# A change to a kernel

A Trainium2 kernel in raw Bass. Each change is traced through the code before it is run; then its result is given, and at the end why.

## The inputs

The reference program's inputs, by name, type and shape:

~~~text
x: float32 [3125, 256]
src: int32 [50000]
dst: int32 [50000]
edge_type_16: int32 [50000]
edge_type_8: int32 [50000]
edge_weight: float32 [50000]
node_type_4: int32 [3125]
L0_gnn_task_embedding: float32 [256]
L0_gnn_edge_emb: float32 [16, 256]
L0_gnn_msg_W: float32 [256, 256]
L0_gnn_msg_b: float32 [256]
L0_gnn_att_W1: float32 [1024, 256]
L0_gnn_att_b1: float32 [256]
L0_gnn_att_W2: float32 [256, 1]
L0_gnn_att_b2: float32 [1]
L0_gnn_edge_scale: float32 []
L0_gnn_ma_W1: float32 [256, 512]
L0_gnn_ma_b1: float32 [512]
L0_gnn_ma_W2: float32 [512, 512]
L0_gnn_ma_b2: float32 [512]
L0_gnn_up_W1: float32 [512, 256]
L0_gnn_up_b1: float32 [256]
L0_gnn_up_W2: float32 [256, 256]
L0_gnn_up_b2: float32 [256]
L0_gnn_ua_W1: float32 [256, 512]
L0_gnn_ua_b1: float32 [512]
L0_gnn_ua_W2: float32 [512, 512]
L0_gnn_ua_b2: float32 [512]
L0_gnn_ln_g: float32 [256]
L0_gnn_ln_b: float32 [256]
L1_gnn_k_linears: float32 [4, 256, 256]
L1_gnn_q_linears: float32 [4, 256, 256]
L1_gnn_v_linears: float32 [4, 256, 256]
L1_gnn_a_linears: float32 [4, 256, 256]
L1_gnn_relation_att: float32 [8, 4, 64, 64]
L1_gnn_relation_msg: float32 [8, 4, 64, 64]
L1_gnn_relation_pri: float32 [8, 4]
L1_gnn_skip: float32 [4]
L2_gnn_W: float32 [8, 256, 64]
L2_gnn_a: float32 [8, 128]
L2_gnn_Wo: float32 [512, 256]
L2_gnn_bo: float32 [256]
L3_gnn_weight: float32 [8, 8192]
~~~

## The kernel

This version passes the check below. Parts that the changes do not touch are left out, as marked.

~~~python
from contextlib import ExitStack
import concourse.bass as bass
from concourse import mybir
F32 = mybir.dt.float32
I32 = mybir.dt.int32
BF16 = mybir.dt.bfloat16
U16 = mybir.dt.uint16
ALU = mybir.AluOpType
ACT = mybir.ActivationFunctionType
AX_X = mybir.AxisListType.X
P = 128
N = 3125
# ... lines 13 to 15 left out
D = 256
KD = D // P
E = 50000
ET = 16
NR = 8
# ... lines 21 to 27 left out
LANES = 8
HALVES = 2
TURN = LANES * HALVES
NCH = -(-(-(-(E + NT * (P - 1)) // P)) // TURN) * TURN
TL = 5
BANK = 512
REC = 8
R_SRC, R_REL, R_DST, R_TYPE, R_W, R_KEY = range(6)
GRP_T = 8
GRP_H = 4
CG = 4
CP = NCH // CG
BIG = 1e30
EPS = 1e-5
assert NT % TL == 0
class At:
    def __init__(self, i, phase, halves, lane, lanes):
        self.i, self.phase, self.half, self.lane = i, phase, phase % halves, lane
        self.item = i * (lanes * halves) + (phase * lanes + lane)
        self.back = phase // halves
    def turns(self, per, plus):
        return self.i * per + (self.back * per + plus)
class Steps:
    def __init__(self, b, name, lanes, halves=1, skewed=False, last_first=False):
        self.last_first = last_first
        if lanes == TL:
            before, b.node_steps = b.node_steps, self
            self.lane = before.lane if before else [b.sem(f"node_lane{j}") for j in range(lanes)]
# ... lines 56 to 59 left out
    def add(self, engine, run, after=None, apart=False, side=False, early=False):
        self.list.append((engine, self.n, run, after, apart, side, early))
        self.n += not side
        return self.n
    def reached(self, at, n):
        return at.i * (self.n * self.halves) + (self.base + self.n * at.phase + n + 1)
    def open_lanes(self, name, eng):
        if name == self.list[0][0]:
            for lane in self.lane:
                eng.sem_inc(lane, 1)
# ... lines 70 to 77 left out
    def queue(self, name, eng, i, phases=(0, 1, -1)):
# ... lines 79 to 82 left out
        for half in range(self.halves):
            for k in range(n_steps):
                for engine, n, run, after, apart, side, early in (reversed(self.list) if self.last_first else self.list):
                    for j, lane in enumerate(self.lane):
                        phase = half - (k < lag[j])
                        now = k - lag[j] + (n_steps if k < lag[j] else 0)
                        if engine != name or n != now + side or phase not in phases:
                            continue
# ... lines 91 to 94 left out
                        if apart:
                            eng.sem_inc(self.ticks, 1)
# ... lines 97 to 99 left out
class Build:
    def __init__(self, nc, ins, out, ctx):
        self.nc, self.ins, self.out, self.ctx = nc, ins, out, ctx
        sb = self.sb
        self.ticks, self.node_steps = self.sem("ticks"), None
        self.arrived = [[self.sem(f"rows{h}{j}") for j in range(LANES)] for h in range(HALVES)]
# ... lines 106 to 112 stand in the diff
        self.iota = sb("iota", [P, P])
        self.iota_b = sb("iota_b", [P, P], BF16)
# ... lines 115 to 118 left out
        self.ps = self.ctx.enter_context(nc.psum_tensor("ps", [P, 8, BANK], F32))
    def sb(self, name, shape, dt=F32, ctx=None):
        return (ctx or self.ctx).enter_context(self.nc.sbuf_tensor(name, shape, dt))
    def sem(self, name):
        return self.ctx.enter_context(self.nc.semaphore(name))
# ... lines 124 to 130 left out
    def turned(self, lane, n=P):
        return self.ps[0:n, lane, 0:P // 2].bitcast(BF16)
# ... lines 133 to 148 left out
BLK = 16
# ... lines 150 to 152 left out
        sb = lambda n, s, d=F32: b.sb(n, s, d, ctx)
# ... lines 154 to 157 left out
        self.before, self.above = sb("before_p", [P, P], BF16), sb("above", [P, P])
        self.part_f, self.total = b.part_f, sb("total", [P, NT])
# ... lines 160 to 163 left out
        sb = lambda n, s, d=F32: b.sb(n, s, d, self.ctx)
        self.rows = sb("rows", [P, RC], I32)
        self.turn = sb("turn", [P, 2, BLK, 2, NT], BF16)
        flat, at = spare.rearrange("p a n -> p (a n)"), 2 * BLK * 2 * NT
# ... lines 168 to 178 left out
def lo_one_hots(e, b, r, blk):
    n, c0 = columns_of(blk), blk * BLK
    return e.tensor_tensor(r.lo_hot[:, blk % 2, 0:n, :], b.iota_b[:, :].unsqueeze(1).to_broadcast([P, n, P]),
                           r.lo_b[:, c0:c0 + n].unsqueeze(2).to_broadcast([P, n, P]), ALU.is_equal)
def sort_edges(b, r, load_more):
    nc, ins, ps = b.nc, b.ins, b.ps
# ... lines 185 to 187 left out
    with ExitStack() as own, nc.Block() as block:
        sb = lambda n, s, d=F32: b.sb(n, s, d, own)
# ... lines 190 to 205 left out
        def _(e):
# ... lines 207 to 214 left out
            for j, s in enumerate(b.stored):
                t0, t1 = j * TL, min(j * TL + NT // TL, NT - 1)
# ... lines 217 to 243 left out
        def _(e):
# ... lines 245 to 292 left out
            H = ps[:, 4, 0:BLK * NT].rearrange("d (j t) -> d t j", j=BLK)
# ... lines 294 to 341 left out
class Ranking:
    def __init__(self, b, r):
        self.b, self.r = b, r
        sem = lambda n: b.sem(f"rank_{n}")
# ... lines 346 to 353 left out
    def sync(self, e):
        r = self.r
        for blk in range(N_BLK):
            n, c0 = columns_of(blk), blk * BLK
# ... lines 358 to 395 left out
    def vector(self, e):
        b, r = self.b, self.r
        def choose(blk):
            n, c0, h = columns_of(blk), blk * BLK, blk % 2
# ... lines 400 to 427 left out
        for blk in range(N_BLK):
            n, c0, h = columns_of(blk), blk * BLK, blk % 2
# ... lines 430 to 482 left out
def node_pass(b, steps, before={}, after={}):
# ... lines 484 to 510 left out
    nc, ins, ps = b.nc, b.ins, b.ps
    steps = Steps(b, "film", 1)
    ld = b.sem("film_loaded")
    sb = lambda n, s, d=F32: b.sb(n, s, d, own)
# ... lines 515 to 554 left out
        for m, (out, add) in enumerate(((r0_t, msg_c), (ce_t, att_c))):
# ... lines 556 to 604 left out
def turn_tile(b, steps, xt, x_t, engine="scalar"):
    def turn(e, at):
        for k in range(KD):
            last = e.transpose(b.ps[:, at.lane, k * P:(k + 1) * P], xt(at)[:, k * P:(k + 1) * P], b.ident[:, :])
        return last
# ... lines 610 to 615 left out
class SlotRows:
    def __init__(self, b, own):
# ... lines 618 to 620 left out
        self.turned, self.kept, self.stored = (b.sem(f"slots_{n}") for n in ("turned", "kept", "stored"))
    def tensor(self, e):
# ... lines 623 to 628 left out
        last.then_inc(self.turned, 1)
    def vector(self, e):
        e.wait_ge(self.turned, 1)
        for bank, kept in ((5, self.kept_rows[0]), (6, self.kept_rows[1])):
            e.tensor_copy(kept[:, :, :], self.b.ps[0:CP, bank, :].rearrange("c (g q) -> c g q", g=CG)).then_inc(self.kept, 1)
    def sync(self, e):
        for n, (dram, kept) in enumerate(((self.dst, self.kept_rows[0]), (self.kind, self.kept_rows[1]))):
            e.wait_ge(self.kept, n + 1)
            e.dma_start(dram.rearrange("(g p) q -> p g q", g=CG), kept[:, :, :]).then_inc(self.stored, 16)
        e.wait_ge(self.stored, 32)
class Messages:
    RING = LANES * HALVES
    FETCH = (0, 1)
    AHEAD = 2 * GRP_H
    PAIRS = NCH // 2
    def __init__(self, b, own, acc, table, parts, w, slot_rows):
        sem, sb = (lambda n: b.sem(f"edge0_{n}")), (lambda n, s, d=F32: b.sb(f"{n}0", s, d, own))
        self.b, self.acc, self.table, self.parts, self.w, self.slot_rows = b, acc, table, parts, w, slot_rows
        self.arrived = [s for half in b.arrived for s in half]
        self.before = b.past
        b.past += -(-NCH // self.RING)
        self.rows = sb("rows_in", [P, self.RING, 2 * D + ET])
        self.dst_row, self.type_row = sb("dst_row", [P, 2, GRP_T, P], BF16), sb("type_row", [3 * ET, 2, GRP_T, P], BF16)
        self.hot_t, self.kind_t = sb("hot_t", [P, 2, GRP_T, P], BF16), sb("kind_t", [3 * ET, 2, GRP_T, P], BF16)
# ... lines 653 to 665 stand in the diff
    def sync(self, e):
        for g in range(NCH // GRP_T):
            if g >= 2:
                e.wait_ge(self.hot_t_made, 2 * (g - 1))
            for t, dram, parts in ((self.dst_row, self.slot_rows.dst, P), (self.type_row, self.slot_rows.kind, 3 * ET)):
                e.dma_start(t[:, g % 2, :, :].rearrange("p c q -> p (c q)"),
                            on_all(dram[g * GRP_T:(g + 1) * GRP_T, :].rearrange("c q -> (c q)"), parts)).then_inc(self.row_in[g % 2], 16)
    def scalar(self, e):
        b, w = self.b, self.w
        for t in range(self.PAIRS + 2):
            if t < self.PAIRS:
                e.wait_ge(self.joined, t + 1)
                e.activation(self.z[:, t % 3, :, :], self.z[:, t % 3, :, :], ACT.Gelu).then_inc(self.active, 1)
            if t < 2:
                continue
            g = (t - 2) // 2
            if t % 2 == 0:
                e.wait_ge(self.dotted, GRP_H * (g + 1))
                e.activation(self.bend[:, g % 3, :], self.dots[:, g % 3, :], ACT.Tanh, bias=w.att_b2[:, :]).then_inc(self.scaled, 1)
                e.wait_ge(self.scaled, 2 * g + 1)
# ... lines 686 to 695 stand in the diff
        return self.b.ps[:, 2 + g % 2, 0:GRP_H * P // 2].bitcast(BF16).rearrange("p (c q) -> p c q", c=GRP_H)
    def tensor(self, e):
        b, w = self.b, self.w
        regs, at = [e.alloc_register(f"edge0_t{j}") for j in range(8)], []
        def fetch(p):
            nonlocal at
            if p >= len(self.FETCH):
                e.wait_ge(self.joined, p - len(self.FETCH) + 1)
            for n in (2 * p, 2 * p + 1):
                if n % GRP_T == 0:
                    e.wait_ge(self.hot_t_made, 2 * (n // GRP_T + 1))
                    e.load(regs, b.tile_of[0:1, n:n + GRP_T])
                    at = [e.snap(r, min_val=0, max_val=NT - 1) for r in regs]
                half, k = n // GRP_T % 2, n % GRP_T
                out = b.ps[:, self.FETCH[p % 2], n % 2 * D:(n % 2 + 1) * D]
                row = b.tile(self.parts, at[k])
# ... lines 712 to 722 stand in the diff
                    e.wait_ge(self.weighted, GRP_H * (g - 1))
# ... lines 724 to 748 stand in the diff
                            ).then_inc(self.hot_t_made, 1)
        def add(n):
            nonlocal at
# ... lines 752 to 758 stand in the diff
            e.tensor_tensor(tile, tile, b.ps[:, 4 + n % 4, 0:D + ET], ALU.add).then_inc(self.added, 1)
        turned_hots(0)
        e.memset(self.acc[:, :, :], 0.0)
        for t in range(self.PAIRS + 4):
            if t % 4 == 1 and t // 4 + 1 < NCH // GRP_T:
                turned_hots(t // 4 + 1)
# ... lines 765 to 771 stand in the diff
                e.tensor_tensor(self.z[:, t % 3, :, :], b.ps[:, self.FETCH[t % 2], :].rearrange("p (c f) -> p c f", c=2),
                                self.rows[:, s:s + 2, 0:D], ALU.add).then_inc(self.joined, 1)
            if t % 2 and t < self.PAIRS:
                g = t // 2
                s = g * GRP_H % self.RING
                kind = b.met[:, g * GRP_H:(g + 1) * GRP_H, R_TYPE:R_TYPE + 1].bitcast(F32)
                e.tensor_tensor(self.rows[:, s:s + GRP_H, 2 * D:2 * D + ET], b.iota[:, 0:ET].unsqueeze(1).to_broadcast([P, GRP_H, ET]),
                                kind.to_broadcast([P, GRP_H, ET]), ALU.is_equal).then_inc(self.kinds, 1)
            if 1 <= t <= self.PAIRS:
                p = t - 1
                g = p // 2
                e.wait_ge(self.active, p + 1)
                if p % 2 == 0 and g >= 3:
                    e.wait_ge(self.scaled, 2 * (g - 3) + 1)
                for k in range(2):
                    z = self.z[:, p % 3, k, :]
                    c = 2 * (p % 2) + k
                    e.tensor_tensor_reduce(z, z, w.att2[:, :], 1.0, 0.0, ALU.mult, ALU.add,
                                           self.dots[:, g % 3, c:c + 1]).then_inc(self.dotted, 1)
            if t >= 4:
                add(2 * (t - 4))
                add(2 * (t - 4) + 1)
    def launch(self):
        with self.b.nc.Block() as block:
            block.gpsimd(self.gpsimd)
            block.sync(self.sync)
# ... lines 798 to 800 left out
def layer0(b):
    nc, ins = b.nc, b.ins
    with ExitStack() as ctx:
        sb = lambda n, s, d=F32, c=ctx: b.sb(n, s, d, c)
# ... lines 805 to 820 left out
        with ExitStack() as own:
            st, x_t = b.sb("stage0", [P, TL, 2 * D], F32, own), b.sb("x_t0", [P, TL, KD, P], F32, own)
            rows = SlotRows(b, own)
            steps, stored, was = Steps(b, "pre0", TL, skewed=True), b.stored, b.stores
            b.stores += 16 * (NT // TL)
            steps.add("scalar", lambda e, at: e.copy(st[:, at.lane, D:2 * D], b.tile(b.xs, at.item)), apart=True,
                      after=lambda e, at: e.wait_ge(stored[at.lane], at.turns(16, was)))
# ... lines 828 to 848 left out
            node_pass(b, steps, before={
# ... lines 850 to 852 left out
                after={"sync": lambda e: (rows.sync(e), b.wait_stores(e)), "tensor": rows.tensor, "vector": rows.vector})
# ... lines 854 to 857 left out
        with ExitStack() as own:
# ... lines 859 to 918 left out
            steps.add("vector", lambda e, at: e.tensor_tensor(Y(at), Y(at), xt[:, at.lane, :], ALU.add))
            norm_steps(b, steps, Y, lambda at: b.tile(b.xs, at.item), stat)
            node_pass(b, steps)
        return rows
RING = 36
WIN = 16
NW = NCH // WIN
assert NW * WIN == NCH and CG * CP == NCH and RING % 2 == 0
class Segments:
    def __init__(self, b, ctx, slot_rows):
        sb = lambda n, s, d=F32: b.sb(n, s, d, ctx)
        self.seams, self.whole, self.through = (sb(n, [H2, NCH], BF16) for n in ("seams", "whole", "through"))
        self.opens = sb("opens", [H2, NW])
        self.masks = {h: b.dram(f"masks{h}", [NCH * h, 4 * P], BF16) for h in (H1, H2)}
        self.dst_rows = slot_rows.dst
        self.ends = b.dram("chunk_ends", [3, NCH])
        shared = [s for half in b.arrived for s in half]
        self.arrived = shared + [b.sem(f"slot{k}") for k in range(len(shared), RING)]
        self.before = [b.past] * len(shared) + [0] * (RING - len(shared))
        self.uses = [2 * len(range(k, NCH, RING)) for k in range(len(shared))]
        b.past = [b.past + n for n in self.uses]
        self.passes, self.sems = 0, {}
        self.b = b
        self.turned, self.kept, self.stored, self.back = (b.sem(f"segments_{n}") for n in ("turned", "kept", "stored", "back"))
    def tensor(self, e, b):
# ... lines 944 to 947 left out
        last.then_inc(self.turned, 1)
    def sem(self, name):
        if name not in self.sems:
            self.sems[name] = self.b.sem(f"attend_{name}")
        return self.sems[name]
    def open_tables(self, b, own):
        sb = lambda n, s, d=F32: b.sb(n, s, d, own)
# ... lines 955 to 957 left out
        self.first, self.last, self.local_f = (sb(f"seg_{k}", [H2, NCH]) for k in ("first", "last", "open"))
    def vector(self, e, b):
        kept, n = self.kept, [0]
        key, segs, same = self.key, self.segs, self.same
        def step(last, wait=True):
# ... lines 963 to 968 left out
        e.wait_ge(self.turned, 1)
# ... lines 970 to 988 left out
    def sync(self, e):
# ... lines 990 to 995 left out
        for h, dram in self.masks.items():
            rows = dram.rearrange("(g p h) f -> h p g f", g=CG, h=h)
            for k in range(h):
                e.dma_start(rows[k], flat).then_inc(self.stored, 16)
# ... lines 1000 to 1005 left out
class Attend:
    def __init__(self, b, seg, own, name, heads, acc, table, word, stride, parts, lent=0):
        sb = lambda n, s, d=F32: b.sb(f"{name}_{n}", s, d, own)
        sem = seg.sem
# ... lines 1010 to 1015 stand in the diff
        self.own_rows, self.lent_rows = sb("rows", [P, RING - lent, stride]), None
# ... lines 1017 to 1020 left out
        self.dst_row, self.hot_t = sb("dst_row", [P, 2, GRP_T, P], BF16), sb("hot_t", [P, 4, GRP_T, P], BF16)
        self.hot = sb("hot", [P, 2, GRP_H, P])
# ... lines 1023 to 1029 left out
        self.onto, self.lead, self.past, self.tail = (sb(n, [H, WIN]) for n in ("onto", "lead", "past", "tail"))
        self.last_in, self.first_last = sb("last_in", [H, WIN]), sb("first_last", [H, 2, WIN])
# ... lines 1032 to 1049 stand in the diff
    def slot(self, n):
        return n % RING
    def rows(self, s, n=1):
        own = RING - self.lent
        part, at = (self.own_rows[:, :, :], s) if s < own else (self.lent_rows, s - own)
        return part[:, at:at + n, :]
    def row(self, n, a, z):
        return self.rows(self.slot(n))[:, :, a:z].rearrange("p a b -> p (a b)")
    def pieces(self, w):
        out, k = [], 0
        while k < WIN:
            s = self.slot(w * WIN + k)
            end = RING - self.lent if s < RING - self.lent else RING
# ... lines 1063 to 1065 left out
        return out
    def gpsimd(self, e):
# ... lines 1068 to 1074 stand in the diff
                                 ).then_inc(self.seg.arrived[self.slot(n)], 16)
    def put_away(self, e):
        e.dma_start(self.kept_xs, self.b.xs[:, :, :].rearrange("p t f -> p (t f)")).then_inc(self.away, 16)
    def lend(self, e, n):
        if n == RING - self.lent:
# ... lines 1080 to 1086 stand in the diff
        return self.b.ps[:, self.HOT, 0:GRP_H * P // 2].bitcast(BF16).rearrange("p (c q) -> p c q", c=GRP_H)
    def sync(self, e):
        seg, H = self.seg, self.heads
        for w in range(NW):
# ... lines 1091 to 1093 left out
            e.dma_start(self.mask[:, w % 2, :, :].rearrange("r m q -> r (m q)"),
                        seg.masks[H][r0:r0 + WIN * H, :]).then_inc(self.mask_in[w % 2], 16)
            for g in range(w * WIN // GRP_T, (w + 1) * WIN // GRP_T):
                if g >= 2:
                    e.wait_ge(self.hot_t_made, self.g0 + g - 1)
                e.dma_start(self.dst_row[:, g % 2, :, :].rearrange("p c q -> p (c q)"),
                            on_all(seg.dst_rows[g * GRP_T:(g + 1) * GRP_T, :].rearrange("c q -> (c q)"))).then_inc(self.row_in[g % 2], 16)
    def constants_vector(self, e):
        b, H, R = self.b, self.heads, self.rows_n
        rows = self.to_rows[:, :].rearrange("h (k j) -> h k j", j=H)
# ... lines 1104 to 1121 left out
    def vector(self, e):
        b, seg, H, R = self.b, self.seg, self.heads, self.rows_n
        regs = [e.alloc_register(f"{self.name}_v{j}") for j in range(8)]
        at = {}
        self.constants_vector(e)
# ... lines 1127 to 1133 stand in the diff
            if n % 8 == 0:
                at["slots"] = self.slots(e, regs, n)
            tile = b.tile(self.acc, at["slots"][n % 8])
            if n % WIN == 0:
                w = n // WIN
                e.wait_ge(self.scale_out, self.w0 + w + 1)
                if n:
# ... lines 1141 to 1147 stand in the diff
        def chain(w, i, late):
            def step(name, last):
# ... lines 1150 to 1155 left out
            seams, whole, through = (t[0:H, w * WIN:(w + 1) * WIN] for t in (seg.seams, seg.whole, seg.through))
            mask = lambda m: self.mask[:, w % 2, m, :]
            at = (i, late)
            if at == (9, True):
                e.wait_ge(self.mask_in[w % 2], 16 * ((self.w0 + w) // 2 + 1))
                e.wait_ge(self.turned, self.w0 + w + 1)
# ... lines 1162 to 1183 left out
                step("past", e.tensor_tensor(self.past[:, 0:WIN - 1], self.lead[:, 1:WIN], seams[:, 1:WIN], ALU.add))
# ... lines 1185 to 1221 left out
        for w in range(NW + 1):
            for i in range(WIN):
# ... lines 1224 to 1232 left out
                if w < NW:
                    if i == 1:
                        turned_hot(w * WIN // GRP_T + 1)
# ... lines 1236 to 1238 left out
                if i == 13 and w + 1 < NW:
                    turned_hot((w + 1) * WIN // GRP_T)
        add(NCH - 2)
        add(NCH - 1)
    def scalar(self, e):
# ... lines 1244 to 1251 stand in the diff
                n = WIN * (w - 1) + i
                if n >= 0:
# ... lines 1254 to 1258 left out
                if w < NW and i == 15:
# ... lines 1260 to 1265 left out
    def tensor(self, e):
        b, H, R = self.b, self.heads, self.rows_n
        regs = [e.alloc_register(f"{self.name}_t{j}") for j in range(8)]
        self.at = {}
        self.constants_tensor(e)
        def turn_hot(g):
            e.wait_ge(self.hot_made, self.c0 // GRP_H + g)
# ... lines 1273 to 1279 stand in the diff
                e.wait_ge(self.hot_made, (self.c0 + n) // GRP_H + 1)
# ... lines 1281 to 1287 stand in the diff
            if i == 8:
                e.wait_ge(self.scored, self.scored_by(w))
                e.transpose(b.ps[0:R, self.TURN, 0:P], self.score[:, :], b.ident[:, :]).then_inc(self.turned, 1)
# ... lines 1291 to 1299 left out
        def scale_up(w):
            small = b.ps[:, self.SMALL, :]
            if w:
                e.wait_ge(self.rescaled, self.w0 + w)
# ... lines 1304 to 1306 left out
        def fetch_pair(w, j):
# ... lines 1308 to 1331 stand in the diff
            @block.sync
# ... lines 1333 to 1341 left out
class Attend1(Attend):
    name = "a1"
    TURN, SMALL, BACK, HOT = 4, 5, 6, 7
# ... lines 1345 to 1352 stand in the diff
        return self.rows(s, m)[:, :, 2 * D:2 * D + H1]
    def scores_of(self, t, k, m):
        return t[:, k * H1:(k + m) * H1].rearrange("p (s h) -> p s h", h=H1)
    def fetch(self, e, n, hot_t, tile):
        pair = n // 2
        if n % 2 == 0:
            e.wait_ge(self.hot_t_made, (self.c0 + n) // GRP_T + 1)
            if pair >= 2:
                e.wait_ge(self.product, pair - 1)
        out = self.b.ps[:, pair % 2, n % 2 * D:(n % 2 + 1) * D]
# ... lines 1363 to 1370 stand in the diff
        s = self.slot(n)
        for m in (n, n + 1):
# ... lines 1373 to 1379 stand in the diff
        if j == 0 and w:
# ... lines 1381 to 1387 left out
    def weigh_scalar(self, e, n):
        row = self.row(n, 0, self.stride)
        for h in range(H1):
            value = row[:, D + h * DK:D + (h + 1) * DK]
            last = e.mul(value, value, row[:, 2 * D + h:2 * D + h + 1])
        last.then_inc(self.weighed, 1)
    def sum_up(self, e, n, hot):
        return e.matmul(self.b.ps[:, 2 + n % 2, 0:D + H1], hot, self.row(n, D, 2 * D + H1), start=True, stop=True)
# ... lines 1396 to 1401 left out
class Attend2(Attend):
    name = "a2"
    TURN, SMALL, BACK, HOT = 6, 7, 6, 1
# ... lines 1405 to 1412 stand in the diff
        return self.rows(s, m).rearrange("p s (g x) -> p s g x", g=G2)[:, :, :, 0:MH]
    def scores_of(self, t, k, m):
        return t[:, k * H2:(k + m) * H2].rearrange("p (s g h) -> p s g h", g=G2, h=MH)
    def fetch(self, e, n, hot_t, tile):
        if n % 2 == 0:
            e.wait_ge(self.hot_t_made, (self.c0 + n) // GRP_T + 1)
            if n % WIN == 0 and n:
                e.wait_ge(self.product, n // WIN)
        row = self.b.tile(self.parts, tile)
# ... lines 1422 to 1435 stand in the diff
        last.then_inc(self.product, 1)
        e.wait_ge(self.product, w + 1)
        e.scalar_tensor_tensor(self.score[:, :], self.total[:, :], 0.2, self.total[:, :], ALU.mult, ALU.max).then_inc(self.scored, 1)
# ... lines 1439 to 1454 left out
    def sum_up(self, e, n, hot):
        for g in range(G2):
            last = e.matmul(self.b.ps[:, 2 + 2 * (n % 2) + g, 0:GW2], hot, self.group(n, g), start=True, stop=True)
        return last
    def add_up(self, e, tile, n):
        both = tile.rearrange("p (g x) -> p g x", g=G2)
        at = 2 + 2 * (n % 2)
# ... lines 1462 to 1483 left out
def relation_tables(b, steps, x_t, weights, stage, stored, table, seen):
    first, per = seen
    half = NR // 2
    for n, (o, g) in enumerate((o, g) for o in range(KD) for g in range(2)):
# ... lines 1488 to 1490 left out
        def evacuate(e, at, o=o, g=g, engine=engine):
# ... lines 1492 to 1494 left out
        steps.add(engine, evacuate,
                  after=(lambda e, at: e.wait_ge(stored[at.lane], at.turns(per, first))) if n < 2 else None)
    def store(e, at):
        rows = table.rearrange("(r n) f -> n r f", r=NR)
# ... lines 1499 to 1516 left out
def layer1(b, w2, seg):
    nc, ins = b.nc, b.ins
    with ExitStack() as ctx:
        sb = lambda n, s, d=F32, c=ctx: b.sb(n, s, d, c)
# ... lines 1521 to 1523 left out
        with ExitStack() as own:
# ... lines 1525 to 1596 left out
            def turned(e, at):
                for m, wt in enumerate((wk, wv)):
                    for o in range(KD):
                        out = b.ps[:, at.lane, (m * KD + o) * P:(m * KD + o + 1) * P]
                        for n, (ty, k) in enumerate((ty, k) for ty in range(NTY) for k in range(KD)):
                            last = e.matmul(out, wt[:, ty, k, o * P:(o + 1) * P], x_ty[:, at.lane, ty, k, :],
                                            start=(n == 0), stop=(n == NTY * KD - 1))
                return last
# ... lines 1605 to 1649 left out
        sb = lambda n, s, d=F32: b.sb(n, s, d, ctx)
# ... lines 1651 to 1698 left out
def layer2(b, w2, w3, seg):
    nc, ins = b.nc, b.ins
    dst_score, table, wo, bo = w2.dst_score, w2.table, w2.wo, w2.bo
    with ExitStack() as ctx:
        sb = lambda n, s, d=F32, c=ctx: b.sb(n, s, d, c)
# ... lines 1704 to 1708 left out
        with ExitStack() as own:
# ... lines 1710 to 1717 left out
            def turn(e, at):
                for k in range(W2 // P):
                    last = e.transpose(b.ps[:, at.lane, k * P:(k + 1) * P], an[:, at.lane, k * P:(k + 1) * P], b.ident[:, :])
                return last
# ... lines 1722 to 1756 left out
class Relations:
    RING = LANES * HALVES
    BANKS = 8
    def __init__(self, b, own, acc, table):
        sem, sb = (lambda n: b.sem(f"sum3_{n}")), (lambda n, s, d=F32: b.sb(n, s, d, own))
        self.b, self.acc, self.table = b, acc, table
# ... lines 1763 to 1776 stand in the diff
    def scalar(self, e):
        b = self.b
# ... lines 1779 to 1787 stand in the diff
        for n in range(NCH):
            e.wait_ge(self.weighted, self.c0 + n + 1)
# ... lines 1790 to 1797 stand in the diff
        e.memset(self.acc[:, :, :], 0.0).then_inc(self.opened, 1)
        for n in range(NCH + 2 * lag):
            if n < NCH and n % GRP_H == 0:
                g = n // GRP_H
                if g >= 2:
                    e.wait_ge(self.weighted, self.c0 + (g - 1) * GRP_H)
                dst = b.met[:, n:n + GRP_H, R_DST:R_DST + 1].bitcast(F32)
                e.tensor_tensor(self.hot[:, g % 2, :, :], b.iota[:, :].unsqueeze(1).to_broadcast([P, GRP_H, P]),
                                dst.to_broadcast([P, GRP_H, P]), ALU.is_equal).then_inc(self.hot_made, 1)
            m = n - 2 * lag
            if m < 0:
                continue
# ... lines 1810 to 1812 left out
            if m == 0:
# ... lines 1814 to 1820 stand in the diff
        with self.b.nc.Block() as block:
# ... lines 1822 to 1828 left out
        sb = lambda n, s, d=F32, c=ctx: b.sb(n, s, d, c)
# ... lines 1830 to 1844 left out
def graph_layers(nc, ins, out):
    with ExitStack() as ctx:
# ... lines 1847 to 1850 left out
        seg, w2 = Segments(b, ctx, slot_rows), Layer2(b, ctx)
# ... lines 1852 to 1879 left out
~~~

## The check

Each version is built for the chip and then run in the instruction-level simulator with its race detector on. The run must end, and the outputs must be finite and agree with the reference within bounds. A version can fail by a data race, a semaphore race, a deadlock, NaN or inf, wrong values, a read of memory that it has not written, or a refusal by the build. The simulator fills memory that was never written with NaN and refuses most reads of bytes that still belong to an earlier tile. The race detector takes semaphore waits and drains, with what follows from them, as order. Queue order serves between TensorE's matmuls and transposes, except in the row-tile case below; on another engine it does not order a compute instruction's write after an earlier compute instruction's read, whatever the distance. It also counts as data races, when nothing orders them, two engines on one PSUM bank and 32-partition quadrant, reads included; two matmuls from different row tiles of one tiling mode into one bank and quadrant; and two Pool instructions in which different Q7 cores both read or both write the same 16 partitions, the cores being counted from each operand's start partition. A wait on an engine's compute instruction covers its earlier compute instructions. Most reads of SBUF or PSUM bytes last written under another tensor's name are refused, padding included.

## Change 1, to the kernel above

~~~diff
--- before.py
+++ after.py
@@ -106,7 +106,7 @@
         self.past = 0
         self.stored, self.stores = [self.sem(f"stored{j}") for j in range(TL)], 16
         self.s_met = self.sem("records_on_chip")
-        self.weighted, self.summed, self.added = (self.sem(f"sum_{n}") for n in ("weighted", "summed", "added"))
+        self.weighted, self.added = (self.sem(f"sum_{n}") for n in ("weighted", "added"))
         self.met = sb("met", [P, NCH, REC], I32)
         self.tile_of = sb("tile_of", [1, NCH], I32)
         self.xs = sb("xs", [P, NT, D])
@@ -653,13 +653,19 @@
         self.z, self.hot_w = sb("z", [P, 3, 2, D]), sb("hot_w", [P, self.AHEAD, P])
         self.dots, self.bend, self.weight = (sb(n, [P, 3, GRP_H]) for n in ("dots", "bend", "weight"))
         self.row_in = [sem("row_in0"), sem("row_in1")]
-        self.hot_t_made, self.fetched, self.joined, self.active = sem("hot_t_made"), sem("fetched"), sem("joined"), sem("active")
-        self.dotted, self.scaled, self.turned, self.kinds = sem("dotted"), sem("scaled"), sem("turned"), sem("kinds")
-        self.weighted, self.summed, self.added = b.weighted, b.summed, b.added
+        self.hot_t_made, self.joined, self.active = sem("hot_t_made"), sem("joined"), sem("active")
+        self.dotted, self.scaled, self.kinds = sem("dotted"), sem("scaled"), sem("kinds")
+        self.turns, self.weighted, self.added = sem("turns"), b.weighted, b.added
+    def fetched(self, p):
+        return p + 1
+    def turned(self, g):
+        return 2 * g + 3
+    def summed(self, n):
+        return n // 2 + 5
     def gpsimd(self, e):
         for n in range(NCH):
             if n >= self.RING and n % 2 == 0:
-                e.wait_ge(self.summed, n - self.RING + 2)
+                e.wait_ge(self.turns, self.summed(n - self.RING + 1))
             e.indirect_dma_start(self.rows[:, n % self.RING, 0:2 * D], None, self.table,
                                  bass.IndirectOffsetOnAxis(ap=self.b.met[:, n, R_SRC:R_SRC + 1], axis=0)
                                  ).then_inc(self.arrived[n % self.RING], 16)
@@ -686,10 +692,10 @@
                 e.activation(self.weight[:, g % 3, :], self.bend[:, g % 3, :], ACT.Identity, scale=w.scale[:, :],
                              bias=b.ones[:, 0:1]).then_inc(self.scaled, 1)
                 e.wait_ge(self.scaled, 2 * g + 2)
-                e.wait_ge(self.turned, g + 1)
+                e.wait_ge(self.turns, self.turned(g))
             for n in (2 * (t - 2), 2 * (t - 2) + 1):
                 if n >= self.AHEAD:
-                    e.wait_ge(self.summed, n - self.AHEAD + 1)
+                    e.wait_ge(self.turns, self.summed(n - self.AHEAD))
                 e.mul(self.hot_w[:, n % self.AHEAD, :], self.turned_hot(g)[:, n % GRP_H, :],
                       self.weight[:, g % 3, n % GRP_H:n % GRP_H + 1]).then_inc(self.weighted, 1)
     def turned_hot(self, g):
@@ -712,11 +718,9 @@
                 for m in range(3):
                     e.matmul(out, self.hot_t[:, half, k, :], row[:, m * D:(m + 1) * D], start=(m == 0), stop=False)
                 last = e.matmul(out, self.kind_t[:, half, k, :], w.ce3[:, :], start=False, stop=True)
-            last.then_inc(self.fetched, 1)
-        fetch(0)
+            return last
+        fetch(0).then_inc(self.turns, 1)
         for t in range(self.PAIRS + 3):
-            if t + 1 < self.PAIRS:
-                fetch(t + 1)
             if t % 2 and t < self.PAIRS:
                 g = t // 2
                 if g >= 2:
@@ -724,25 +728,25 @@
                 for k in range(GRP_H):
                     n = g * GRP_H + k
                     last = e.transpose(self.turned_hot(g)[:, k, :], self.hot_t[:, n // GRP_T % 2, n % GRP_T, :], b.ident_b[:, :])
-                last.then_inc(self.turned, 1)
-            if t < 3:
-                continue
-            for n in (2 * (t - 3), 2 * (t - 3) + 1):
+            for n in (2 * (t - 3), 2 * (t - 3) + 1) if t >= 3 else ():
                 e.wait_ge(self.weighted, n + 1)
                 if n % GRP_H == 0:
                     e.wait_ge(self.kinds, n // GRP_H + 1)
                 if n >= 4:
                     e.wait_ge(self.added, n - 3)
-                e.matmul(b.ps[:, 4 + n % 4, 0:D + ET], self.hot_w[:, n % self.AHEAD, :],
-                         self.rows[:, n % self.RING, D:2 * D + ET], start=True, stop=True).then_inc(self.summed, 1)
+                last = e.matmul(b.ps[:, 4 + n % 4, 0:D + ET], self.hot_w[:, n % self.AHEAD, :],
+                                self.rows[:, n % self.RING, D:2 * D + ET], start=True, stop=True)
+            if t + 1 < self.PAIRS:
+                last = fetch(t + 1)
+            last.then_inc(self.turns, 1)
     def vector(self, e):
         b, w = self.b, self.w
         regs, at = [e.alloc_register(f"edge0_v{j}") for j in range(8)], []
         def turned_hots(g):
             e.wait_ge(self.row_in[g % 2], 32 * (g // 2 + 1))
             if g >= 2:
-                e.wait_ge(self.fetched, (g - 1) * GRP_T // 2)
-                e.wait_ge(self.turned, (g - 1) * GRP_T // GRP_H)
+                e.wait_ge(self.turns, self.fetched((g - 1) * GRP_T // 2 - 1))
+                e.wait_ge(self.turns, self.turned((g - 1) * GRP_T // GRP_H - 1))
             e.tensor_scalar(self.hot_t[:, g % 2, :, :], self.dst_row[:, g % 2, :, :], b.part_f[:, :], None, ALU.is_equal
                             ).then_inc(self.hot_t_made, 1)
             e.tensor_scalar(self.kind_t[:, g % 2, :, :], self.type_row[:, g % 2, :, :], b.part_type[0:3 * ET, :], None, ALU.is_equal
@@ -752,7 +756,7 @@
             if n % 8 == 0:
                 e.load(regs, b.tile_of[0:1, n:n + 8])
                 at = [e.snap(r, min_val=0, max_val=NT - 1) for r in regs]
-            e.wait_ge(self.summed, n + 1)
+            e.wait_ge(self.turns, self.summed(n))
             if n:
                 e.wait_ge(self.added, n)
             tile = b.tile(self.acc, at[n % 8])
@@ -765,7 +769,7 @@
             if t < self.PAIRS:
                 for n in (2 * t, 2 * t + 1):
                     e.wait_ge(self.arrived[n % self.RING], 16 * (self.before + n // self.RING + 1))
-                e.wait_ge(self.fetched, t + 1)
+                e.wait_ge(self.turns, self.fetched(t))
                 if t >= 3:
                     e.wait_ge(self.dotted, 2 * (t - 2))
                 s = 2 * t % self.RING
@@ -1010,6 +1014,7 @@
         self.b, self.seg, self.heads, self.acc, self.table, self.word = b, seg, heads, acc, table, word
         self.parts, self.rows_n = parts, WIN * heads
         self.c0, self.w0, self.g0 = seg.passes * NCH, seg.passes * NW, seg.passes * NCH // GRP_T
+        self.t0 = seg.passes * ((NW + 1) * WIN + 1)
         seg.passes += 1
         R, H = self.rows_n, heads
         self.width = table.shape[1]
@@ -1032,18 +1037,24 @@
         self.fall, self.keep_r, self.diag = sb("fall", [H, 1]), sb("keep_r", [H, 1]), sb("diag", [H, H])
         self.open_hot, self.other = sb("open_hot", [H, P]), sb("other", [H, P])
         self.row_in, self.mask_in = [sem("row_in0"), sem("row_in1")], [sem("mask_in0"), sem("mask_in1")]
-        self.hot_t_made, self.fetched, self.hot_out = sem("hot_t_made"), sem("fetched"), sem("hot_out")
+        self.hot_t_made, self.turns = sem("hot_t_made"), sem("turns")
         self.scored, self.product = b.sem(f"{name}_scored"), b.sem(f"{name}_product")
         self.turned, self.ends_out, self.spread, self.turned_back, self.scale_out = (
             sem(n) for n in ("turned", "ends_out", "spread", "turned_back", "scale_out"))
         self.chain, self.exped, self.kept_r = sem("chain"), sem("exped"), sem("kept_r")
         self.hot_made, self.weighed, self.weighed_v = sem("hot_made"), sem("weighed"), sem("weighed_v")
-        self.summed, self.added, self.rescaled = sem("summed"), sem("added"), sem("rescaled")
+        self.added, self.rescaled = sem("added"), sem("rescaled")
         self.prep = b.sem(f"{name}_constants")
     STEPS = ("run", "most", "ends_in", "open", "carry", "onto", "lead", "past", "tail", "last_in", "through", "first",
              "picked", "edge", "most_1", "most_2", "fall", "below", "diag")
     def chained(self, w, name):
         return (self.w0 + w) * len(self.STEPS) + self.STEPS.index(name) + 1
+    def summed(self, n):
+        return self.t0 + n + WIN + 2
+    def fetched(self, w, j):
+        return self.t0 + max(1, w * WIN + j)
+    def hot_out(self, g):
+        return self.t0 + g * GRP_H + WIN - 2
     def here(self, n):
         k = self.slot(n)
         return 16 * (self.seg.before[k] + self.c0 // NCH * len(range(k, NCH, RING)) + n // RING + 1)
@@ -1068,7 +1079,7 @@
         b = self.b
         for n in range(NCH):
             if n >= RING and n % 2 == 0:
-                e.wait_ge(self.summed, self.c0 + n - RING + 2)
+                e.wait_ge(self.turns, self.summed(n - RING + 1))
             self.lend(e, n)
             e.indirect_dma_start(self.row(n, 0, self.width), None, self.table,
                                  bass.IndirectOffsetOnAxis(ap=b.met[:, n, self.word:self.word + 1], axis=0)
@@ -1080,7 +1091,7 @@
             e.wait_ge(self.away, 16)
     def bring_back(self, e):
         last = max(n for n in range(NCH) if self.slot(n) >= RING - self.lent)
-        e.wait_ge(self.summed, self.c0 + last + 1)
+        e.wait_ge(self.turns, self.summed(last))
         e.dma_start(self.b.xs[:, :, :].rearrange("p t f -> p (t f)"), self.kept_xs).then_inc(self.back, 16)
         e.wait_ge(self.back, 16)
     def unturned(self):
@@ -1127,7 +1138,7 @@
         def turned_hot(g):
             e.wait_ge(self.row_in[g % 2], 16 * ((self.g0 + g) // 2 + 1))
             if g >= 4:
-                e.wait_ge(self.hot_out, (self.c0 + (g - 3) * GRP_T) // GRP_H)
+                e.wait_ge(self.turns, self.hot_out((g - 3) * GRP_T // GRP_H - 1))
             e.tensor_scalar(self.hot_t[:, g % 4, :, :], self.dst_row[:, g % 2, :, :], b.part_f[:, :], None, ALU.is_equal
                             ).then_inc(self.hot_t_made, 1)
         def add(n):
@@ -1141,7 +1152,7 @@
                     e.wait_ge(self.added, self.c0 + n)
                 self.rescale(e, tile, b.ps[:, self.SMALL, 128:128 + H]).then_inc(self.rescaled, 1)
                 e.wait_ge(self.rescaled, self.w0 + w + 1)
-            e.wait_ge(self.summed, self.c0 + n + 1)
+            e.wait_ge(self.turns, self.summed(n))
             if n % WIN:
                 e.wait_ge(self.added, self.c0 + n)
             self.add_up(e, tile, n).then_inc(self.added, 1)
@@ -1244,8 +1255,8 @@
         H = self.heads
         def hot_rows(g):
             if g >= 2:
-                e.wait_ge(self.summed, self.c0 + (g - 1) * GRP_H)
-            e.wait_ge(self.hot_out, self.c0 // GRP_H + g + 1)
+                e.wait_ge(self.turns, self.summed((g - 1) * GRP_H - 1))
+            e.wait_ge(self.turns, self.hot_out(g))
             e.copy(self.hot[:, g % 2, :, :], self.unturned()).then_inc(self.hot_made, 1)
         for w in range(NW + 1):
             for i in range(WIN):
@@ -1273,7 +1284,7 @@
             for k in range(GRP_H):
                 n = g * GRP_H + k
                 last = e.transpose(self.unturned()[:, k, :], self.hot_t[:, n // GRP_T % 4, n % GRP_T, :], b.ident_b[:, :])
-            last.then_inc(self.hot_out, 1)
+            return last
         def total(n):
             e.wait_ge(self.weighed, self.c0 + n + 1)
             if n % GRP_H == 0:
@@ -1281,7 +1292,7 @@
             self.wait_weighed_v(e, n)
             if n >= 2:
                 e.wait_ge(self.added, self.c0 + n - 1)
-            self.sum_up(e, n, self.hot[:, n // GRP_H % 2, n % GRP_H, :]).then_inc(self.summed, 1)
+            return self.sum_up(e, n, self.hot[:, n // GRP_H % 2, n % GRP_H, :])
         def chain(w, i):
             small = b.ps[:, self.SMALL, :]
             flat = lambda t: t[:, :, :].rearrange("r a k -> r (a k)")
@@ -1308,24 +1319,29 @@
             for m in (w * WIN + 2 * j, w * WIN + 2 * j + 1):
                 if m % 8 == 0:
                     self.at = self.slots(e, regs, m)
-                self.fetch(e, m, self.hot_t[:, m // GRP_T % 4, m % GRP_T, :], self.at[m % 8])
+                last = self.fetch(e, m, self.hot_t[:, m // GRP_T % 4, m % GRP_T, :], self.at[m % 8])
+            return last
         fetch_pair(0, 0)
         for w in range(NW + 1):
             for i in range(WIN):
-                n = WIN * (w - 1) + i
+                n, last = WIN * (w - 1) + i, None
+                if n % GRP_H == 1 and 0 <= n // GRP_H + 1 < NCH // GRP_H:
+                    last = turn_hot(n // GRP_H + 1)
+                if w < NW and i < 7:
+                    last = fetch_pair(w, i + 1)
+                if i == 15 and w + 1 < NW:
+                    last = fetch_pair(w + 1, 0)
                 if n >= 1:
-                    total(n - 1)
-                if n % GRP_H == 1 and 0 <= n // GRP_H + 1 < NCH // GRP_H:
-                    turn_hot(n // GRP_H + 1)
-                if w < NW and i < 7:
-                    fetch_pair(w, i + 1)
-                if i == 15 and w + 1 < NW:
-                    fetch_pair(w + 1, 0)
+                    last = total(n - 1)
+                if last:
+                    last.then_inc(self.turns, 1)
+                else:
+                    e.sem_inc(self.turns, 1)
                 if w < NW:
                     chain(w, i)
                 if n >= 0 and i == 0:
                     scale_up(w - 1)
-        total(NCH - 1)
+        total(NCH - 1).then_inc(self.turns, 1)
     def launch(self, also_sync=None, done_sync=None, before_vector=None):
         with self.b.nc.Block() as block:
             block.gpsimd(self.gpsimd)
@@ -1345,8 +1361,6 @@
     def __init__(self, b, seg, own, acc, table, q_parts):
         super().__init__(b, seg, own, self.name, H1, acc, table, R_REL, 2 * D + H1, q_parts, lent=12)
         self.prod = b.sb("a1_prod", [P, 2, 2, D], F32, own)
-    def fetched_by(self, n):
-        return (self.c0 + n) // 2
     def scored_by(self, w):
         return (w + 1) * (WIN // 2)
     def weights(self, s, m):
@@ -1363,8 +1377,7 @@
         row = self.b.tile(self.parts, tile)
         for k in range(3):
             last = e.matmul(out, hot_t, row[:, k * D:(k + 1) * D], start=(k == 0), stop=(k == 2))
-        if n % 2:
-            last.then_inc(self.fetched, 1)
+        return last
     def score_vector(self, e, w, j):
         b, pair = self.b, w * WIN // 2 + j
         n = 2 * pair
@@ -1373,7 +1386,7 @@
             e.wait_ge(self.seg.arrived[self.slot(m)], self.here(m))
         if pair >= 2:
             e.wait_ge(self.scored, pair - 1)
-        e.wait_ge(self.fetched, self.fetched_by(n + 2))
+        e.wait_ge(self.turns, self.fetched(w, j))
         e.tensor_tensor(self.prod[:, pair % 2, :, :], b.ps[:, pair % 2, :].rearrange("p (c f) -> p c f", c=2),
                         self.rows(s, 2)[:, :, 0:D], ALU.mult).then_inc(self.product, 1)
         e.wait_ge(self.product, pair + 1)
@@ -1405,8 +1418,6 @@
     def __init__(self, b, seg, own, acc, table, parts):
         super().__init__(b, seg, own, self.name, H2, acc, table, R_SRC, G2 * GW2, parts, lent=12)
         self.total = b.sb("a2_total", [P, WIN * H2], F32, own)
-    def fetched_by(self, n):
-        return (self.c0 + n) // 2
     def scored_by(self, w):
         return w + 1
     def weights(self, s, m):
@@ -1422,14 +1433,13 @@
         k = n % WIN
         for p in range(3):
             last = e.matmul(self.b.ps[:, 0, k * H2:(k + 1) * H2], hot_t, row[:, p * H2:(p + 1) * H2], start=(p == 0), stop=(p == 2))
-        if n % 2:
-            last.then_inc(self.fetched, 1)
+        return last
     def score_vector(self, e, w, j):
         for m in (w * WIN + 2 * j, w * WIN + 2 * j + 1):
             e.wait_ge(self.seg.arrived[self.slot(m)], self.here(m))
         if j < WIN // 2 - 1:
             return
-        e.wait_ge(self.fetched, self.fetched_by((w + 1) * WIN))
+        e.wait_ge(self.turns, self.fetched(w, j))
         for k, m, s in self.pieces(w):
             last = e.tensor_tensor(self.scores_of(self.total, k, m), self.scores_of(self.b.ps[:, 0, 0:WIN * H2], k, m),
                                    self.weights(s, m), ALU.add)
@@ -1763,14 +1773,14 @@
         self.arrived = [s for half in b.arrived for s in half]
         self.before = b.past
         self.rows = sb("rows_in3", [P, self.RING, D])
-        self.hot, self.hot_w = sb("hot3", [P, 2, GRP_H, P]), sb("hot_w3", [P, GRP_H, P])
+        self.hot, self.hot_w = sb("hot3", [P, 2, GRP_H, P]), sb("hot_w3", [P, 2, GRP_H, P])
         self.hot_made = sem("hot_made")
-        self.weighted, self.summed, self.added, self.c0 = b.weighted, b.summed, b.added, NCH
-        self.opened = sem("opened")
+        self.weighted, self.added, self.c0 = b.weighted, b.added, NCH
+        self.summed, self.opened = sem("groups_summed"), sem("opened")
     def gpsimd(self, e):
         for n in range(NCH):
             if n >= self.RING and n % GRP_H == 0:
-                e.wait_ge(self.summed, self.c0 + n - self.RING + GRP_H)
+                e.wait_ge(self.summed, (n - self.RING) // GRP_H + 1)
             e.indirect_dma_start(self.rows[:, n % self.RING, :], None, self.table,
                                  bass.IndirectOffsetOnAxis(ap=self.b.met[:, n, R_REL:R_REL + 1], axis=0)
                                  ).then_inc(self.arrived[n % self.RING], 16)
@@ -1779,9 +1789,9 @@
         for n in range(NCH):
             if n % GRP_H == 0:
                 e.wait_ge(self.hot_made, n // GRP_H + 1)
-            if n >= GRP_H:
-                e.wait_ge(self.summed, self.c0 + n - GRP_H + 1)
-            e.mul(self.hot_w[:, n % GRP_H, :], self.hot[:, n // GRP_H % 2, n % GRP_H, :],
+                if n >= 2 * GRP_H:
+                    e.wait_ge(self.summed, n // GRP_H - 1)
+            e.mul(self.hot_w[:, n // GRP_H % 2, n % GRP_H, :], self.hot[:, n // GRP_H % 2, n % GRP_H, :],
                   b.met[:, n, R_W:R_W + 1].bitcast(F32)).then_inc(self.weighted, 1)
     def tensor(self, e):
         b = self.b
@@ -1790,8 +1800,10 @@
             e.wait_ge(self.arrived[n % self.RING], 16 * (self.before[n % self.RING] + n // self.RING + 1))
             if n >= self.BANKS:
                 e.wait_ge(self.added, self.c0 + n - self.BANKS + 1)
-            e.matmul(b.ps[:, n % self.BANKS, 0:D], self.hot_w[:, n % GRP_H, :], self.rows[:, n % self.RING, :],
-                     start=True, stop=True).then_inc(self.summed, 1)
+            last = e.matmul(b.ps[:, n % self.BANKS, 0:D], self.hot_w[:, n // GRP_H % 2, n % GRP_H, :], self.rows[:, n % self.RING, :],
+                            start=True, stop=True)
+            if n % GRP_H == GRP_H - 1:
+                last.then_inc(self.summed, 1)
     def vector(self, e):
         b, lag = self.b, GRP_H
         regs, at = [e.alloc_register(f"sum3_v{j}") for j in range(8)], []
@@ -1814,7 +1826,7 @@
                 e.wait_ge(self.opened, 1)
             else:
                 e.wait_ge(self.added, self.c0 + m)
-            e.wait_ge(self.summed, self.c0 + m + 1)
+            e.wait_ge(self.summed, m // GRP_H + 1)
             tile = b.tile(self.acc, at[m % 8])
             e.tensor_tensor(tile, tile, b.ps[:, m % self.BANKS, 0:D], ALU.add).then_inc(self.added, 1)
     def launch(self):
~~~

### Trace

1. Hunks in order.
- Build: `b.summed` goes.
- Messages: `fetched`, `turned` and `summed` become formulas over one semaphore, `turns`. The gpsimd, scalar and vector waits are rewritten. The tensor loop puts `fetch(t + 1)` last, with one increment per trip (banks 0 to 7 keep their roles).
- Attend: the same idea with `turns` and base `t0`. Trip order becomes turn_hot, fetch_pair, total. Empty trips do `e.sem_inc(self.turns, 1)`. `fetched_by` goes.
- Relations: `hot_w3` is [P,2,4,P] and a new `summed` counts groups of four.

2. Constants. NT = 25 (3125 nodes over 128). E + 25·127 = 53175, over 128 rounds up to 416, a multiple of 16. NCH = 416, PAIRS = 208, NW = 26.

3. Messages counts. `fetch(0).then_inc(self.turns, 1)` gives 1, and trip t leaves t+2.
- fetch(p) sits in trip p-1, leaving p+1, which is `p + 1`.
- Group g is transposed in trip 2g+1, leaving 2g+3.
- Chunk n is summed in trip n//2+3, leaving n//2+5.
- Ends: fetch(207) is in trip 206, leaving 208. Chunk 415 is in trip 210, leaving 212 = 207+5.
- Trip 0 binds `last` through fetch(1), and trips 208 to 210 through the matmuls. Each matmul or transpose gets at most one increment.

4. Can the later fetch close a cycle? Tensor trip t needs weighted pair t-3, added through pair t-5, and, in fetch(t+1), joined ≥ t.
- Weighted pair t-3 is scalar trip t-1, which needs joined ≥ t and, if even, dotted through pair t-2 and turned ≤ t.
- Joined pair t-1 needs `fetched(t-1)` = t, the end of tensor trip t-2.
- Vector trip t ends on `summed(2*(t-4))` = t+1, the end of tensor trip t-1; that trip needs joined ≥ t-1, already given.
- At t = 100: tensor needs scalar trip 99, which needs vector pair 99, which needs tensor trip 98. Every edge goes back, so no cycle.

5. `turned_hots(g)` in vector trip 4g-3 waits `fetched(4g-5)` = 4g-4 and `turned(2g-3)` = 4g-3, the end of trip 4g-5. That trip's fetch(4g-4) starts at chunk 8(g-1) and wants `hot_t_made` ≥ 2g, which sets 0 to g-1 give. Set g is not needed there, so this closes.

6. Messages reuse.
- gpsimd at n = 16 waits summed(1) = 5, trip 3, covering slots 0 and 1.
- hot_w at n = 8 waits summed(0) = 5.
- fetch banks still wait on `joined`, bank 2+g%2 on `weighted`, and banks 4 to 7 on `added`.
- The Trainium skill's TensorE page says matmuls complete in program order, so an increment on a trip's last one covers the earlier ones.

7. Attend counts. Trip T = 16w+i leaves t0+T+1.
- total(n) is in trip n+17, leaving n+18 = `n + WIN + 2`. Chunk 415 has the final increment: 433.
- fetch_pair(w,j) is in trip 16w+j-1, leaving 16w+j. Pair (0,0) precedes the loop, and `max(1, ...)` waits for trip 0.
- turn_hot(g) runs at n = 4g-3, T = 4g+13, leaving 4g+14 = `g * GRP_H + WIN - 2`. g = 0 is n = -3, where -3%4 = 1 and -3//4+1 = 0.
- A pass gives 27·16+1 = 433 increments, and `t0` is taken before `seg.passes += 1`. The next pass starts aligned.

8. Does the new Attend order deadlock? All three calls already preceded chain(w,i) in the same trip, so only their mutual order matters.
- turn_hot(g) wants hot_made ≥ g. The displaced total(4g-4) opens a group and wants `(c0+n)//GRP_H + 1` = g as well, so nothing is added.
- fetch_pair(w,0) at (w-1,15) wants turned_hot(2w), from vector (w-1,13). With the adds two trips behind, as the two closing adds suggest, that vector trip needs summed(16w-21), tensor (w-1,12): earlier.
- fetch_pair(w,i+1) in Attend1 wants product 8w+i, the score of pair i-1, whose fetch ended in trip (w,i-2).
- vector turned_hot(2w+2) at i = 13 waits hot_out(4w-3), trip (w,1): earlier.
- The lines placing hot_rows in scalar are left out. total(4g-4) preceded turn_hot(g) before the change too, so that chunk's weighing was already required; only the short fetch is new.

9. Attend reuse.
- `hot` slot g%2 waits summed(4g-5), the last chunk of group g-2.
- rows at n = 36 wait summed(1), covering slots 0 and 1.
- hot_t set g waits hot_out(2g-7), the last group of set g-4; its fetches ran earlier still.
- HOT is bank 7 or 1, apart from the fetch and sum banks, so reordering makes no new bank pair.

10. The empty trips. With w = 0, trips i = 7 to 12 and i = 14 have no `turn_hot`, `fetch_pair` or `total` and do `e.sem_inc(self.turns, 1)`. Trip 6's fetch_pair(0,7) should supply the seventh increment that vector awaits as fetched(0,7) = 7. Could the bare increments of trips 7 and 8 arrive first? The Trainium skill's PSUM page warns that an increment on a trailing sequencer-only instruction is no completion signal. From trip 9 on, `e.wait_ge(self.scored, ...)` at i = 8 orders the fetches first. Trip 14 stands alike behind trip 13's turn_hot(0), hot_out(0) = 14; the chain lines between are partly left out.

11. How the check sees step 10. Its rule is that a wait on an engine's compute instruction covers that engine's earlier compute instructions, and TensorE queue order serves between its matmuls and transposes. Taken as a TensorE instruction, the increment of trip 7 covers trip 6, and value 7 belongs to trip 6. Existing `eng.sem_inc` calls show the operation builds, not that it is ordered. How `sem_inc` is lowered is not printed, so this stays the open risk.

12. Relations.
- scalar group G ≥ 2 waits summed G-1, so group G-2 has left hot_w slot G%2.
- tensor signals at n%4 = 3. gpsimd n = 16 waits 1, covering slots 0 to 3. Vector m waits m//4+1; the last is 415//4+1 = 104, the group total.
- Tensor chunk n wants added n-7, in group G-2 or before, whose group signal is already out. No group waits on itself.
- `weighted` and `added` both end Messages at 416 = c0.
- hot_w3 grows by 2 KiB per partition; the total cannot be formed from the printed lines.

13. Weighing. Every formula matches its trip at both ends, buffer reuse keeps its guard, and the moved calls depend only on earlier trips. The riskiest new access is vector reading bank 1 for pair 7 of the first window, closed by trip 6's increment together with TensorE order over trip 7's `sem_inc`. If that order is not granted, a semaphore race is the first failure. The forecast is a pass, with that reservation.

Verdict before the run: it passes the check (chance of passing: 64 in 100).

### Result

The version failed with a semaphore race.

~~~text
SemaphoreRace: PE (I-41631) increments semaphore 215:attend_turns from 7 to 8 and is not ordered after DVE (I-33656)'s wait for it >= 6, which can be met by PE (I-41586) (incremented it to 6) and also by this update: on hardware the wait may pass after either.
~~~

## Trying a fix

Step 10 found it: the increment from 7 to 8 is trip 7's bare `e.sem_inc(self.turns, 1)`; DVE's 6 is `fetched(0, 6)`, counted up to trip 5. Every empty trip, 14 included, must first await the earlier increments.

~~~diff
--- before.py
+++ after.py
@@ -1337,4 +1337,5 @@
                     last.then_inc(self.turns, 1)
                 else:
+                    e.wait_ge(self.turns, self.t0 + w * WIN + i)
                     e.sem_inc(self.turns, 1)
                 if w < NW:
~~~

Trip T starts at `t0 + T`, so TensorE's wait for `t0 + w * WIN + i` counts exactly the increments already issued and cannot block on a later one. Each bare increment then follows all that any earlier wait counted, trip 14's included. No count or buffer changes. A hidden fault in later Attend windows or Relations remains possible, since some wait lines are left out; a pass is likely. Chance of passing: 85 in 100.

The patched version passed the check.

The pass confirms that trip order was what the bare increments lacked. The patch cures the fault: the increment of an earlier trip's last matmul or transpose must have arrived before a later empty trip raises `turns`. It gives up TensorE's freedom to go on, in the empty trips of a pass's first window, while earlier fetches, or before trip 14 the transposes of `turn_hot(0)`, finish. Waits in trips 7 and 14 alone look sufficient, which no run tested. The patched version was not run on a chip.

## Why change 1 failed

The Trainium skill's PSUM page gives the deciding rule: a sequencer-only instruction, semaphore operations included, waits for earlier engine instructions to be dispatched, not completed. Before the change, `last.then_inc(self.fetched, 1)` and `last.then_inc(self.hot_out, 1)` sat on the matmuls and transposes themselves. After it, trip 7's bare increment is ordered neither after VectorE's wait for 6 nor after the increments through trip 5 which that wait counts; an increment that a wait does not count races with it only when both orders are missing.

By that page a chip could be harmed (not run): VectorE could read a fetch bank before its matmuls finish, giving stale data or a PSUM collision.

The trace in hindsight. Step 10 asked the right question. Step 11 went wrong with "Taken as a TensorE instruction, the increment of trip 7 covers trip 6". It assumed that `sem_inc` counts as an engine instruction and that queue order applies, against the PSUM page step 10 had just cited, whose sequencer-only class names semaphore operations. The lowering is indeed not printed, and step 11 rightly said that existing calls show no order, but that page already gave the reading to plan for. Step 13 repeats the error in "closed by trip 6's increment together with TensorE order".

Of the fetch waits, step 10 tested only value 7. In Attend1, `e.wait_ge(self.product, pair - 1)` for pair 7 gives 6, which orders the vector waits through pair 5 and leaves pair 6's wait as the first exposed. Its second doubt, trip 14's increment behind `turn_hot(0)`, has no printed line closing it and was also let go; the patched version waits there for trip 13's increment.

To carry over. When one semaphore counts both increments attached to engine instructions, such as matmuls, and bare `sem_inc` steps on the same queue, treat each bare one as able to land before the engine instructions ahead of it complete, unless a wait on their completion or a drain stands between, and check every wait whose value it could then meet early. Such a wait is safe if the bare increment is ordered after the wait itself, or after the increments that the wait counts.
